# A change to a kernel

A Trainium2 kernel in Tile. Each change is traced through the code before it is run; then its result is given, and at the end why.

## The inputs

From the reference program:

~~~python
kernel_name = 'mk_conv_attn_hybrid_d4_conv_nhwc128_c1eae9'
~~~

The reference program's inputs, by name, type and shape:

~~~text
x: float32 [2, 64, 64, 128]
L0_conv_W_in: float32 [512, 128]
L0_conv_conv_w: float32 [256, 1, 3, 3]
L0_conv_conv_b: float32 [256]
L0_conv_x_proj_w: float32 [4, 40, 256]
L0_conv_dt_proj_w: float32 [4, 256, 8]
L0_conv_dt_proj_b: float32 [4, 256]
L0_conv_A_logs: float32 [1024, 16]
L0_conv_Ds: float32 [1024]
L0_conv_ln_w: float32 [256]
L0_conv_ln_b: float32 [256]
L0_conv_W_out: float32 [128, 256]
L1_conv_kernel: float32 [3, 3, 128, 128]
L1_conv_bias: float32 [128]
L1_conv_offset_w: float32 [3, 3, 128, 18]
L1_conv_offset_b: float32 [18]
L2_attn_W_in: float32 [128, 512]
L2_attn_W_delta: float32 [256, 256]
L2_attn_W_B: float32 [256, 256]
L2_attn_W_C: float32 [256, 256]
L2_attn_W_out: float32 [256, 128]
L2_attn_A: float32 [256, 256]
L2_attn_D: float32 [256]
L2_ffn_sigma: float32 [16]
L2_ffn_phi: float32 [4096, 16]
L2_ffn_M_u: float32 [4, 3, 128, 128]
L2_ffn_M_phi_plus: float32 [4, 16, 128, 128]
L2_ffn_M_phi_minus: float32 [4, 16, 128, 128]
L2_ffn_log_weights: float32 [4]
L2_ffn_gumbel: float32 [4]
L3_attn_Wq: float32 [128, 128]
L3_attn_bq: float32 [128]
L3_attn_Wk: float32 [128, 128]
L3_attn_bk: float32 [128]
L3_attn_Wv: float32 [128, 128]
L3_attn_bv: float32 [128]
L3_ffn_gate_w: float32 [64, 128]
L3_ffn_gate_b: float32 [64]
L3_ffn_weight1: float32 [64, 129, 512]
L3_ffn_weight2: float32 [64, 513, 128]
~~~

## The kernel

This version passes the check below. Parts that the changes do not touch are left out, as marked.

~~~python
from contextlib import ExitStack
import numpy as np
import concourse.bass as bass
import concourse.tile as tile
from concourse import mybir
from concourse.masks import make_identity
F32 = mybir.dt.float32
I32 = mybir.dt.int32
BF16 = mybir.dt.bfloat16
AF = mybir.ActivationFunctionType
ALU = mybir.AluOpType
AX = mybir.AxisListType
PSUM = bass.MemoryType.PSUM
DRAM = bass.MemoryType.DRAM
P = 128
B, HH, WW, C = 2, 64, 64, 128
L = HH * WW
NT = B * L // P
NTB = L // P
N = 512
# ... lines 21 to 25 left out
NPHI = PAD + L // 2
TS = 67
class Ctx:
    def __init__(self, tc, ins, pool):
        self.tc, self.nc, self.ins = tc, tc.nc, ins
        nc = tc.nc
        self.ident = pool.tile([P, P], F32, name="ident")
        make_identity(nc, self.ident)
# ... lines 34 to 41 left out
        at, n = PV[name]
        return self.pv[:, at : at + n]
    def r(self, name):
        at, n = RV[name]
        return self.rv[:, at : at + n]
    def copy(self, out, in_):
        self.turn ^= 1
        if self.turn:
            self.nc.vector.tensor_copy(out, in_)
        else:
            self.nc.scalar.copy(out, in_)
# ... lines 53 to 62 left out
def to_channels(k, ps, out, tile_of, n):
    for g in range(0, n, 4):
        pt = ps.tile([P, N], F32, name="pt", tag="ps")
        for j in range(4):
            k.nc.tensor.transpose(pt[:, j * P : (j + 1) * P], tile_of(g + j), k.ident)
        k.copy(out[:, g * P : (g + 4) * P], pt)
def layernorm(k, pool, ps, t0, n, tag, xn=None, xt=None):
# ... lines 70 to 77 left out
    def normalised(i):
        if xn is not None:
# ... lines 80 to 84 left out
    if xt is None:
# ... lines 86 to 114 left out
def layer0(k):
    tc, nc, ins, X = k.tc, k.nc, k.ins, k.X
    T = N
    NC = L // T
    with ExitStack() as es:
        enter = es.enter_context
        cst = enter(tc.tile_pool(name="l0c", bufs=1))
        big = enter(tc.tile_pool(name="l0b", bufs=1))
        dr = enter(tc.tile_pool(name="l0d", bufs=1, space=DRAM))
# ... lines 124 to 129 left out
        for a in (0, 32, 64):
            nc.vector.tensor_copy(sel[a : a + 16], k.ident[a : a + 16, a : a + 16].unsqueeze(2).to_broadcast([16, 16, P]))
# ... lines 132 to 139 left out
        for i in range(8):
            nc.vector.tensor_scalar(dd[:, i, :], k.ident, k.v("ds")[:, i : i + 1], None, ALU.mult)
        U = big.tile([P, 2, L], F32, name="U")
        Y = big.tile([P, 2, L], F32, name="Y")
        zs = dr.tile([2, P, B * L], F32, name="zs")
        for b in range(B):
            Xb = X[:, b * NTB : (b + 1) * NTB, :]
            with ExitStack() as e2:
                pre = e2.enter_context(tc.tile_pool(name=f"l0p{b}", bufs=1))
                wk = e2.enter_context(tc.tile_pool(name=f"l0w{b}", bufs=3))
                ps = e2.enter_context(tc.tile_pool(name=f"l0ps{b}", bufs=6, space=PSUM))
# ... lines 151 to 154 left out
                xt = pre.tile([P, L], F32, name="xt")
                to_channels(k, ps, xt, lambda i: Xb[:, i, :], NTB)
                groupnorm(k, pre, ps, gmat, xt, "gn")
                for h in range(2):
                    for q in range(8):
# ... lines 160 to 163 left out
                        nc.sync.dma_start(out=zs[h, :, b * L + q * N : b * L + (q + 1) * N], in_=z)
                dw = pre.tile([P, 18, P], F32, name="dw")
                for j in range(18):
                    nc.vector.tensor_scalar(dw[:, j, :], k.ident, k.v("conv_w")[:, j : j + 1], None, ALU.mult)
                for h in range(2):
                    xp = pre.tile([P, 66, 66], F32, name="xp", bufs=2)
                    zero_frame(nc, xp)
                    for q in range(8):
                        px = ps.tile([P, N], F32, name="px", tag="ps")
                        nc.tensor.matmul(px, w_in[:, h * P : (h + 1) * P], xt[:, q * N : (q + 1) * N], start=True, stop=True)
                        k.copy(xp[:, 1 + 8 * q : 9 + 8 * q, 1:65], px.rearrange("p (h w) -> p h w", w=WW))
# ... lines 175 to 180 left out
            with ExitStack() as e2:
                ch = e2.enter_context(tc.tile_pool(name=f"l0h{b}", bufs=2))
                sm = e2.enter_context(tc.tile_pool(name=f"l0s{b}", bufs=1))
                wk = e2.enter_context(tc.tile_pool(name=f"l0k{b}", bufs=3))
                bcp = e2.enter_context(tc.tile_pool(name=f"l0e{b}", bufs=2, space=DRAM))
                ps = e2.enter_context(tc.tile_pool(name=f"l0ys{b}", bufs=1, space=PSUM))
                pc_ = e2.enter_context(tc.tile_pool(name=f"l0yc{b}", bufs=1, space=PSUM))
                pa = e2.enter_context(tc.tile_pool(name=f"l0ya{b}", bufs=4, space=PSUM))
                py = e2.enter_context(tc.tile_pool(name=f"l0yp{b}", bufs=1, space=PSUM))
                stt = sm.tile([P, 16, 2], F32, name="stt")
                def prologue(kk, c, got):
                    uc = ch.tile([P, 2, T], F32, name="uc")
                    for h in range(2):
                        if kk % 2:
                            src = U[:, h, :].rearrange("p (g i w j) -> p w g j i", g=4, i=16, w=4)[:, c // 2, 2 * (c % 2) : 2 * (c % 2) + 2]
                            for g in range(2):
                                nc.scalar.copy(uc[:, h, g * 256 : (g + 1) * 256].rearrange("p (j i) -> p j i", j=16), src[:, g])
                        else:
                            src = U[:, h, (c // 2) * 1024 : (c // 2 + 1) * 1024].rearrange("p (i w j) -> p w i j", i=16, w=4)
                            for g in range(2):
                                nc.scalar.copy(uc[:, h, g * 256 : (g + 1) * 256].rearrange("p (i j) -> p i j", i=16), src[:, 2 * (c % 2) + g])
# ... lines 202 to 207 left out
                    nc.scalar.copy(xd, px)
# ... lines 209 to 211 left out
                    nc.scalar.copy(cs, xd[:80])
                    dt = ch.tile([P, 2, T], F32, name="dt")
                    du = ch.tile([P, 2, T], F32, name="du")
                    e = sm.tile([P, 2, T], F32, name="e")
                    u = sm.tile([P, 2, T], F32, name="u")
                    for h in range(2):
# ... lines 218 to 221 left out
                        if h == 0:
                            r = sm.tile([80, T], F32, name="r")
# ... lines 224 to 227 left out
                    nc.scalar.copy(cs[32:64], r[32:64])
                    nc.scalar.copy(cs[64:80], r[64:80])
# ... lines 230 to 235 left out
                    nc.scalar.copy(cs[64:80], r[64:80])
# ... lines 237 to 245 left out
                    got.append((uc, bc, cs, dt, du))
                todo = [(kk, ci) for kk in (0, 2, 1, 3) for ci in range(NC)]
                at = lambda i: (todo[i][0], NC - 1 - todo[i][1] if todo[i][0] >= 2 else todo[i][1])
                ready = []
                for _ in prologue(*at(0), ready):
# ... lines 251 to 259 left out
                def add_up(kk, c, yp):
                    for h in range(2):
# ... lines 262 to 264 left out
                        else:
                            o = Y[:, h, c * T : (c + 1) * T]
                            if kk == 0:
                                nc.scalar.copy(o, yp[:, h, :])
                            else:
                                nc.vector.tensor_tensor(o, yp[:, h, :], o, ALU.add)
                with tc.manual_schedule():
                    rows, pcn, last, save = spread(ready[0][1], 0), c_row(ready[0][2], 0), None, None
                    for it, (kk, ci) in enumerate(todo):
                        c = at(it)[1]
                        uc, bc, cs, dt, du = ready.pop()
                        steps = prologue(*at(it + 1), ready) if it + 1 < len(todo) else iter(())
                        s_ = slice(None, None, -1) if kk >= 2 else slice(None)
                        for n in range(16):
                            if n % 4 == 0:
                                br = rows
                            S = wk.tile([P, 2, T], F32, name="S", bufs=4)
# ... lines 282 to 287 left out
                            if save is not None:
                                nc.scalar.copy(*save)
                                save = None
                            if ci < NC - 1:
                                save = stt[:, n, :], (S[:, :, 0] if kk >= 2 else S[:, :, T - 1])
                            if n == 0:
                                if last is not None:
                                    add_up(*last)
# ... lines 296 to 298 left out
                                last = kk, c, yp
# ... lines 300 to 302 left out
                            if n == 14:
                                for _ in steps:
# ... lines 305 to 307 left out
                            elif ready:
                                pcn = c_row(ready[0][2], 0)
                            if n % 4 == 2:
                                if n < 14:
                                    rows = spread(bc, n // 4 + 1)
                                elif ready:
                                    rows = spread(ready[0][1], 0)
                            for h in range(2):
                                nc.tensor.matmul(yp[:, h, :], k.ident, M[:, h, :], start=False, stop=n == 15)
                    add_up(*last)
            with ExitStack() as e2:
                wk = e2.enter_context(tc.tile_pool(name=f"l0f{b}", bufs=2))
                ps = e2.enter_context(tc.tile_pool(name=f"l0fs{b}", bufs=6, space=PSUM))
                for q in range(8):
                    s = slice(q * N, (q + 1) * N)
                    zt = wk.tile([P, 2, N], F32, name="zt")
                    nc.sync.dma_start(out=zt, in_=zs[:, :, b * L + q * N : b * L + (q + 1) * N].rearrange("h p t -> p h t"))
# ... lines 325 to 346 left out
def zero_table(k, pool, table):
    nc = k.nc
    row = B * TS * 4
# ... lines 350 to 353 left out
def layer1(k, table):
    tc, nc, ins, X = k.tc, k.nc, k.ins, k.X
    with ExitStack() as es:
        enter = es.enter_context
        cst = enter(tc.tile_pool(name="l1c", bufs=1))
# ... lines 359 to 362 left out
        with ExitStack() as e2:
            pre = e2.enter_context(tc.tile_pool(name="l1p", bufs=1))
            ps = e2.enter_context(tc.tile_pool(name="l1ps", bufs=6, space=PSUM))
# ... lines 366 to 372 left out
            for b in range(B):
                xt = pre.tile([P, L], F32, name="xt1")
# ... lines 375 to 380 left out
                for g in range(0, NTB, 4):
                    pt = ps.tile([P, N], F32, name="pt1", tag="ps")
                    for j in range(4):
                        nc.tensor.transpose(pt[:, j * P : (j + 1) * P], xt[:, (g + j) * P : (g + j + 1) * P], k.ident)
                    k.copy(xk[:, g : g + 4, :].rearrange("p a c -> p (a c)"), pt)
# ... lines 386 to 392 left out
                ot = pre.tile([18, L], F32, name="ot1")
                for q in range(8):
# ... lines 395 to 398 left out
                    k.copy(ot[:, q * N : (q + 1) * N], po[:18, :])
                for g in range(0, NTB, 16):
                    pt = ps.tile([P, N], F32, name="pt2", tag="ps")
                    for j in range(16):
                        nc.tensor.transpose(pt[:, j * 18 : (j + 1) * 18], ot[:, (g + j) * P : (g + j + 1) * P], k.ident[:18, :18])
# ... lines 404 to 425 left out
            for b in range(B):
# ... lines 427 to 434 left out
        with ExitStack() as e2:
            gp = e2.enter_context(tc.tile_pool(name="l1g", bufs=3))
            wk = e2.enter_context(tc.tile_pool(name="l1w", bufs=2))
            ps = e2.enter_context(tc.tile_pool(name="l1gs", bufs=6, space=PSUM))
            po_ = e2.enter_context(tc.tile_pool(name="l1go", bufs=2, space=PSUM))
            for t in range(NT):
# ... lines 441 to 456 left out
                for g, n in ((0, 4), (4, 4), (8, 1)):
                    pv = ps.tile([P, N], F32, name="pv1", tag="ps")
                    for o in range(n):
                        for q in range(4):
                            nc.tensor.matmul(pv[:, o * P : (o + 1) * P], V[:, (g + o) * 4 + q, :], k.ident, start=q == 0, stop=q == 3)
                    nc.scalar.copy(vt[:, g * P : (g + n) * P], pv[:, : n * P])
# ... lines 463 to 467 left out
def norm_tokens(k, rs, sh):
    tc, nc, X = k.tc, k.nc, k.X
    with tc.tile_pool(name="l2n", bufs=1) as pre:
# ... lines 471 to 478 left out
def mixing_weights(k, dr, es):
    tc, nc, ins = k.tc, k.nc, k.ins
    wdr = dr.tile([4, 16, P, 2 * C], F32, name="wdr")
    mdr = dr.tile([4, P, 3 * C], F32, name="mdr")
    cst = es.enter_context(tc.tile_pool(name="f2c", bufs=1))
    wp = es.enter_context(tc.tile_pool(name="f2w", bufs=2))
    def work():
# ... lines 486 to 496 left out
        nc.vector.tensor_scalar(y4, y4, one[:, 1:2], None, ALU.mult)
        nc.vector.tensor_reduce(one[:, 0:1], y4, AX.X, ALU.max)
        nc.vector.tensor_scalar(h4, y4, one[:, 0:1], None, ALU.is_equal)
        nc.vector.tensor_copy(t4[:, 0:1], h4[:, 0:1])
        for i in range(1, 4):
            nc.vector.tensor_tensor(t4[:, i : i + 1], t4[:, i - 1 : i], h4[:, i : i + 1], ALU.max)
        for i in range(3, 0, -1):
            nc.vector.tensor_tensor(h4[:, i : i + 1], t4[:, i : i + 1], t4[:, i - 1 : i], ALU.subtract)
        nc.vector.tensor_tensor(w4, h4, y4, ALU.subtract)
        nc.vector.tensor_tensor(w4, w4, y4, ALU.add)
        sg = cst.tile([P, 16], F32, name="sg")
        rt = cst.tile([P, 16], F32, name="rt")
        iv = cst.tile([P, 16], F32, name="iv")
        src = k.r("sigma")
        for i in range(2):
            nc.scalar.activation(rt, src, AF.Sqrt)
            nc.vector.tensor_scalar(iv, rt, 1e-30, None, ALU.max)
            nc.vector.reciprocal(iv, iv)
            nc.vector.tensor_tensor(iv, iv, src, ALU.mult)
            nc.vector.tensor_tensor(iv, iv, rt, ALU.add)
            nc.vector.tensor_scalar(sg, iv, 0.5, None, ALU.mult)
            src = sg
        def segments(out, m):
            nc.vector.tensor_scalar(out[:, 3], m[:, 0], w4[:, 0:1], None, ALU.mult)
            for i in range(1, 4):
                nc.vector.scalar_tensor_tensor(out[:, 3 - i], m[:, i], w4[:, i : i + 1], out[:, 4 - i], ALU.mult, ALU.add)
        mu = cst.tile([P, 4, 3 * C], F32, name="mu")
        nc.sync.dma_start(out=mu.rearrange("d i (t e) -> d i t e", e=C), in_=ins["mu2"].rearrange("i t d e -> d i t e"))
        mus = cst.tile([P, 4, 3 * C], F32, name="mus")
        segments(mus, mu)
        nc.sync.dma_start(out=mdr.rearrange("g d e -> d g e"), in_=mus)
        for f in range(16):
            m = wp.tile([P, 4, 2, C], F32, name="m")
            nc.sync.dma_start(out=m[:, :, 0, :], in_=ins["mpp2"][:, f].rearrange("i d e -> d i e"))
            nc.sync.dma_start(out=m[:, :, 1, :], in_=ins["mpm2"][:, f].rearrange("i d e -> d i e"))
            s = wp.tile([P, 4, 2, C], F32, name="smf")
            segments(s, m)
            nc.vector.tensor_scalar(s, s, sg[:, f : f + 1], None, ALU.mult)
            w = wp.tile([P, 4, 2, C], F32, name="wf")
            nc.vector.tensor_tensor(w[:, :, 0], s[:, :, 0], s[:, :, 1], ALU.add)
            nc.vector.tensor_tensor(w[:, :, 1], s[:, :, 0], s[:, :, 1], ALU.subtract)
            nc.sync.dma_start(out=wdr[:, f].rearrange("g d e -> d g e"), in_=w.rearrange("d g l e -> d g (l e)"))
        return wdr, mdr
    return work
def layer2(k, x1, x3, rs, sh, wdr, mdr):
    tc, nc, ins = k.tc, k.nc, k.ins
    T = N
    NB = T // P
    NCH = L // T
    DG = 8
    NG = 256 // DG
    R = 4
    HKW = 2 * (13 * P + DW)
    with ExitStack() as es:
        enter = es.enter_context
        cst = enter(tc.tile_pool(name="l2c", bufs=1))
        gc = enter(tc.tile_pool(name="l2g", bufs=2))
        sm = enter(tc.tile_pool(name="l2s", bufs=1))
        rp = enter(tc.tile_pool(name="l2r", bufs=3))
        sp = enter(tc.tile_pool(name="l2h", bufs=3))
        zp = enter(tc.tile_pool(name="l2z", bufs=2))
        fp = enter(tc.tile_pool(name="l2f", bufs=3))
        ddr = enter(tc.tile_pool(name="l2d", bufs=2, space=DRAM))
        pa = enter(tc.tile_pool(name="l2pa", bufs=3, space=PSUM))
        pz_ = enter(tc.tile_pool(name="l2pz", bufs=1, space=PSUM))
# ... lines 562 to 568 stand in the diff
        w_o = cst.tile([P, 2, C], F32, name="w_o2")
        for dst, src in ((a_t, "a2"), (w_o, "w_out2")):
            nc.sync.dma_start(out=dst, in_=ins[src].rearrange("(a p) c -> p a c", p=P))
        state = cst.tile([P, 2, 256], F32, name="state")
        perm = cst.tile([P, 2, 64], F32, name="perm")
        for a in range(2):
            nc.vector.tensor_copy(perm[:, a, :], k.ident[:, a::2][:, ::-1])
        ur = cst.tile([P, 2, 16, C], F32, name="ur")
        hk = cst.tile([P, HKW], F32, name="hk")
        halo = cst.tile([P, 2], F32, name="halo")
        def chunk(x, b, c):
            t0 = b * L + c * T
            return x[t0 : t0 + T, :].rearrange("(i p) c -> p i c", p=P)
        def prologue(b, c, got):
            xi = sm.tile([P, NB, C], F32, name="xi", tag="s2")
            nc.sync.dma_start(out=xi, in_=chunk(x1, b, c))
            for _ in range(4):
                yield
            pt = ps.tile([P, N], F32, name="pt", tag="ps")
            for j in range(NB):
                i = b * NTB + c * NB + j
                o = sm.tile([P, C], F32, name="xn", bufs=2)
                nc.scalar.activation(o, xi[:, j, :], AF.Identity, bias=sh[:, i : i + 1], scale=rs[:, i : i + 1])
                nc.tensor.transpose(pt[:, j * P : (j + 1) * P], o, k.ident)
                yield
            xt = sm.tile([P, T], F32, name="xt2", tag="s2")
            nc.scalar.copy(xt, pt)
            xtd = ddr.tile([P, T], F32, name="xtd")
            nc.sync.dma_start(out=xtd, in_=xt)
            yield
            xs = sm.tile([P, 2, N], F32, name="xs", tag="s4")
            for h in range(2):
                px = ps.tile([P, N], F32, name="px2", tag="ps")
                nc.tensor.matmul(px, w_in[:, h * P : (h + 1) * P], xt, start=True, stop=True)
                yield
                nc.scalar.copy(xs[:, h, :], px)
            ea = cst.tile([P, 2, 256], F32, name="ea")
            g = gc.tile([P, 2, T], F32, name="g")
            cv = gc.tile([P, 2, T], F32, name="cv")
            drow = ddr.tile([256, T], F32, name="drow")
            for w_, what in (("w_delta2", 0), ("w_b2", 1), ("w_c2", 2)):
                w = cst.tile([P, 2, 256], F32, name="w")
                nc.sync.dma_start(out=w, in_=ins[w_].rearrange("(a p) c -> p a c", p=P))
                yield
                yield
                if what == 0:
                    pd = ps.tile([P, N], F32, name="pd0", tag="ps")
                    for i in range(2):
                        nc.tensor.matmul(pd[:, :256], xs[:, i, 0:1].to_broadcast([P, P]), w[:, i, :], start=i == 0, stop=i == 1)
                    yield
                    yield
                    nc.vector.tensor_tensor(ea, a_t, pd[:, :256].unsqueeze(1).to_broadcast([P, 2, 256]), ALU.mult)
                    yield
                    nc.scalar.activation(ea, ea, AF.Exp)
                for h in range(2):
                    pw = ps.tile([P, N], F32, name="pw2", tag="ps")
                    for i in range(2):
                        nc.tensor.matmul(pw, w[:, i, h * P : (h + 1) * P], xs[:, i, :], start=i == 0, stop=i == 1)
                    yield
                    yield
                    if what == 0:
                        d = sm.tile([P, N], F32, name="d", tag="s2")
                        nc.scalar.copy(d, pw)
                        nc.sync.dma_start(out=drow[h * P : (h + 1) * P, :], in_=d)
                    elif what == 1:
                        nc.vector.tensor_tensor(g[:, h, :], pw, xs[:, h, :], ALU.mult)
                    else:
                        nc.scalar.copy(cv[:, h, :], pw)
            got.append((xtd, g, cv, drow, ea))
        def epilogue(b, c, xtd, zd):
            def load_xt(q2):
                xt = sm.tile([P, 2 * P], F32, name="xt3", tag="s2")
# ... lines 641 to 643 left out
            y = sm.tile([P, NG * NB, DG], F32, name="y2", tag="s4")
# ... lines 645 to 648 left out
            for q2 in range(0, NB, 2):
                if q2 > 0:
                    xt = load_xt(q2)
                for _ in range(4):
# ... lines 653 to 657 left out
                zt = sm.tile([P, 2, 256], F32, name="zt2", tag="s2")
# ... lines 659 to 667 left out
                for q in range(2):
                    for h in range(2):
                        nc.tensor.transpose(pt[:, (2 * q + h) * P : (2 * q + h + 1) * P], zt[:, q, h * P : (h + 1) * P], k.ident)
                yield
                yt = sm.tile([P, 2, 2, P], F32, name="yt2", tag="s2")
                nc.scalar.copy(yt.rearrange("p q h t -> p (q h t)"), pt)
# ... lines 674 to 678 left out
                o = sm.tile([P, 2, C], F32, name="xo", tag="s2")
# ... lines 680 to 684 left out
                nc.sync.dma_start(out=chunk(x2, b, c)[:, q2 : q2 + 2, :], in_=o)
        def inputs(b, c, box):
            xu = sm.tile([P, NB, C], F32, name="xu", tag="s2b")
            nc.sync.dma_start(out=xu, in_=chunk(x2, b, c))
            for _ in range(4):
                yield
            st = sm.tile([P, NB, 6], F32, name="stf")
            mv = sm.tile([P, NB, 2], F32, name="mvf")
            v = sm.tile([P, NB, 4], F32, name="vf")
# ... lines 694 to 703 left out
            nc.vector.reciprocal(r, t)
            nc.gpsimd.tensor_tensor(t, r, r, ALU.mult)
            nc.gpsimd.tensor_tensor(t, t, va, ALU.mult)
            nc.gpsimd.tensor_scalar(t, t, -0.5, 1.5, ALU.mult, ALU.add)
            nc.gpsimd.tensor_tensor(r, r, t, ALU.mult)
            nc.gpsimd.tensor_tensor(m, mv[:, :, 0], r, ALU.mult)
            nc.gpsimd.tensor_scalar(m, m, -1.0, None, ALU.mult)
            yield
            yield
            for i in range(NB):
                if i % 2:
                    yield
                nc.scalar.activation(xu[:, i, :], xu[:, i, :], AF.Identity, bias=v[:, i, 3:4], scale=v[:, i, 1:2])
            yield
            pt = ps.tile([P, N], F32, name="ptf", tag="ps")
            for i in range(NB):
                nc.tensor.transpose(pt[:, i * P : (i + 1) * P], xu[:, i, :], k.ident)
            yield
            xc = sm.tile([P, 2 + T], F32, name="xc")
            if c == 0:
                nc.gpsimd.memset(xc[:, 0:2], 0.0)
            else:
                nc.scalar.copy(xc[:, 0:2], halo)
            nc.scalar.copy(xc[:, 2:], pt)
            nc.scalar.copy(halo, xc[:, T:])
            yield
            pr = ps.tile([P, 2, 2, C], F32, name="pr", tag="ps")
            for a in range(2):
                for i in range(NB):
                    nc.tensor.matmul(pr[64 - 64 * (i % 2) : 128 - 64 * (i % 2), a, i // 2, :], perm[:, a, :], xu[:, i, :], start=True, stop=True)
            yield
            nc.scalar.copy(ur[:, :, 2 * c : 2 * c + 2, :], pr)
            box["xc"] = xc
            yield
        def convolve(b, c, lo, hi, box):
            t0 = c * 256
            np_ = min(hi, 2 * c) - lo
            near = hi == 2 * c + 2
            seg = {0: 0, 1: 1, 2: 2, 3: 2}.get(c, 3)
            todo = [(f, o) for f in range(16) for o in range(2)]
            wh = (np_ - 1) * P + DW
            slots = min(4, HKW // wh)
            ds, ms = {}, {}
            def hslot(i):
                return hk[:, i % slots * wh : (i % slots + 1) * wh]
            def load_h(i):
                if np_ > 0 and i < len(todo):
                    row = ins["phi2"][todo[i][0], todo[i][1], 0:1]
                    at = t0 - (lo + np_ - 1) * P + PAD - P
                    nc.sync.dma_start(out=hslot(i), in_=bass.AP(row.tensor, row.offset + at, [[1, P], [1, wh]]))
            def load_d(i):
                if near and i < len(todo):
                    f, o = todo[i]
                    t = fp.tile([P, DW], F32, name="hd")
                    row = ins["phi2"][f, o, 0:1]
                    nc.sync.dma_start(out=t, in_=bass.AP(row.tensor, row.offset + PAD - P, [[1, P], [1, DW]]))
                    ds[i] = t
            def load_m(f):
                if f < 16:
                    ms[f] = fp.tile([P, 2, C], F32, name="mw", bufs=2)
                    nc.sync.dma_start(out=ms[f], in_=wdr[seg, f].rearrange("d (l e) -> d l e", e=C))
            load_m(0)
            for i in range(slots - 1):
                load_h(i)
            for i in range(2):
                load_d(i)
# ... lines 770 to 775 stand in the diff
            acc = box["acc"]
            full, late = [], []
# ... lines 778 to 788 stand in the diff
                    late.append((now[0], f, o, e))
            load_m(1)
            n4 = 0
            for ui, (f, o) in enumerate(todo):
                load_d(ui + 2)
                load_h(ui + slots - 1)
                mm = []
                for a in range(2):
                    par, at = (a, 1) if o == 0 else (1 - a, a)
                    mm += [(a, par, hslot(ui), lo + j, (np_ - 1 - j) * P + at, 256) for j in range(np_)]
                    if near:
                        mm += [(a, par, ds[ui], 2 * c, at, 256), (a, par, ds[ui], 2 * c + 1, at, 128)]
                while len(full) > 1:
                    yield 1
                    behind()
                pe = pf.tile([P, 2, 256], F32, name="pef")
                for i, (a, par, h, j, at, n) in enumerate(mm):
                    nc.tensor.matmul(pe[:, a, 256 - n :], ur[:, par, j, :], h[:, at : at + n], start=i == 0, stop=i + 1 == len(mm))
                    n4 += 1
                    if i + 1 == len(mm):
                        full.append((now[0], f, o, pe))
                    if n4 == 2:
                        n4 = 0
                        yield 2
                        behind()
# ... lines 814 to 832 stand in the diff
            yield
            xo = sm.tile([P, NB, C], F32, name="xf", tag="s2b")
            nc.sync.dma_start(out=xo, in_=chunk(x2, b, c))
            yield
            yield
            yield
            nc.vector.tensor_tensor(xo, pt.rearrange("p (a c) -> p a c", c=C), xo, ALU.add)
            nc.sync.dma_start(out=chunk(x3, b, c), in_=xo)
# ... lines 841 to 847 stand in the diff
                n = next(q[0], q)
                if n is not q:
# ... lines 850 to 860 stand in the diff
            i, r = divmod(r, 256 // R)
            if i < len(todo):
                row = rp.tile([P, R, T], F32, name="row")
                nc.sync.dma_start(out=row, in_=ready[i][3][r * R : (r + 1) * R, :].partition_broadcast(P))
                rows[i, r] = row
        def make_inputs(r):
            i, r = divmod(r, 256 // R)
            if i < len(todo):
                d = r * R
                gi, q = divmod(d, DG)
                if q == 0:
                    Ss[i, gi] = sp.tile([P, 2, DG, T], F32, name="S")
                S = Ss[i, gi][:, :, q : q + R, :]
                row, g, ea = rows[i, r], ready[i][1], ready[i][4]
                nc.gpsimd.tensor_tensor(S, row.unsqueeze(1).to_broadcast([P, 2, R, T]), g.unsqueeze(2).to_broadcast([P, 2, R, T]), ALU.mult)
                if todo[i][1] > 0:
                    if d in (0, 2 * DG):
                        m = slice(0, 256 - 2 * DG) if d == 0 else slice(256 - 2 * DG, 256)
                        nc.gpsimd.tensor_tensor(state[:, :, m], state[:, :, m], ea[:, :, m], ALU.mult)
                    nc.gpsimd.tensor_tensor(S[:, :, :, 0], S[:, :, :, 0], state[:, :, d : d + R], ALU.add)
        def contract(i, gi, zd):
            S, cv = Ss.pop((i, gi)), ready[i][2]
            yield
            yield
            for q2 in range(0, NB, 2):
                Z = pz_.tile([P, 2, DG, 32], F32, name="Z")
                for q in range(2):
                    for h in range(2):
                        for j in range(4):
                            s = slice((q2 + q) * P + 32 * j, (q2 + q) * P + 32 * j + 32)
                            nc.tensor.matmul(Z[32 * j : 32 * j + 32, q], cv[:, h, s], S[:, h, :, s], start=h == 0, stop=h == 1)
                    spent[0] += 3
                    yield
                    if q == 0:
                        yield
                ze = zp.tile([P, 2, 32, DG], F32, name="ze")
                nc.scalar.copy(ze.rearrange("p q t e -> p q e t"), Z)
                nc.sync.dma_start(out=zd[gi, q2 : q2 + 2].rearrange("q p t e -> p q (t e)"), in_=ze.rearrange("p q t e -> p q (t e)"))
                if q2 == 0:
                    yield
        with tc.manual_schedule():
            got = []
            for _ in prologue(*todo[0], got):
                pass
            ready[0] = got.pop()
# ... lines 906 to 912 stand in the diff
                if i + 1 < len(todo):
                    pro = prologue(*todo[i + 1], got)
                for gi in range(NG):
                    for j in range(DG):
                        d = gi * DG + j
                        r = i * (256 // R) + d // R
                        if d % R == 0:
                            load_row(r + 2)
                            make_inputs(r + 1)
                        S = Ss[i, gi]
                        row = rows[i, d // R]
                        for h in range(2):
                            dA = pa.tile([P, T], F32, name="dA2")
                            nc.scalar.activation(dA, row[:, j % R, :], AF.Exp, scale=a_t[:, h, d : d + 1])
                            s = S[:, h, j, :]
                            nc.vector.tensor_tensor_scan(s, dA, s, 0.0, ALU.mult, ALU.add)
                        if j == 2 and save is not None:
                            nc.scalar.copy(*save)
# ... lines 931 to 949 stand in the diff
                    zq.append(contract(i, gi, zd))
# ... lines 951 to 961 stand in the diff
        enter = es.enter_context
        cst = enter(tc.tile_pool(name="a3c", bufs=1))
        pool = enter(tc.tile_pool(name="a3p", bufs=2))
        wk = enter(tc.tile_pool(name="a3w", bufs=4))
        ps = enter(tc.tile_pool(name="a3ps", bufs=6, space=PSUM))
        pk = enter(tc.tile_pool(name="a3pk", bufs=2, space=PSUM))
        wq = cst.tile([P, C], F32, name="wq")
        nc.sync.dma_start(out=wq, in_=ins["wq3"])
        wkv = cst.tile([P, 2, C], F32, name="wkv")
        nc.sync.dma_start(out=wkv[:, 0, :], in_=ins["wk3"])
        nc.sync.dma_start(out=wkv[:, 1, :], in_=ins["wv3"])
        for b in range(B):
            xt = pool.tile([P, L], F32, name="xt3")
            layernorm(k, pool, ps, b * NTB, NTB, "ln3", xt=xt)
            qt = pool.tile([P, L], F32, name="qt")
            for q in range(8):
                s = slice(q * N, (q + 1) * N)
                pq = ps.tile([P, N], F32, name="pq3", tag="ps")
                nc.tensor.matmul(pq, wq, xt[:, s], start=True, stop=True)
                nc.scalar.activation(qt[:, s], pq, AF.Exp, bias=k.v("bq"))
            kvp = pk.tile([P, C], F32, name="kvp")
            for i in range(NTB):
                pkv = ps.tile([P, 2, C], F32, name="pkv", tag="ps")
                flat = pkv.rearrange("p a c -> p (a c)")
                nc.tensor.matmul(flat, xt[:, i * P : (i + 1) * P], wkv.rearrange("p a c -> p (a c)"), start=True, stop=True)
                kv = wk.tile([P, 2, C], F32, name="kv")
                nc.vector.tensor_tensor(kv.rearrange("p a c -> p (a c)"), flat, k.r("bkv"), ALU.add)
                nc.scalar.activation(kv[:, 0, :], kv[:, 0, :], AF.Exp)
                nc.tensor.matmul(kvp, kv[:, 0, :], kv[:, 1, :], start=i == 0, stop=i == NTB - 1)
            kvs = pool.tile([P, C], F32, name="kvs")
            nc.vector.tensor_copy(kvs, kvp)
            for g in range(0, NTB, 4):
                po = ps.tile([P, N], F32, name="po4", tag="ps")
                for j in range(4):
                    nc.tensor.matmul(po[:, j * P : (j + 1) * P], qt[:, (g + j) * P : (g + j + 1) * P], kvs, start=True, stop=True)
                o = X[:, b * NTB + g : b * NTB + g + 4, :]
                nc.vector.tensor_tensor(o, po.rearrange("p (a c) -> p a c", c=C), o, ALU.add)
def layer3f(k, out):
    tc, nc, ins, X = k.tc, k.nc, k.ins, k.X
    NE, EG, HF = 64, 8, 512
    with ExitStack() as es:
        enter = es.enter_context
        cst = enter(tc.tile_pool(name="m3c", bufs=1))
        wp1 = enter(tc.tile_pool(name="m3w1", bufs=4))
        G = cst.tile([P, L], F32, name="G3")
        xw = cst.tile([P, NE, 32], F32, name="xw")
        nc.gpsimd.memset(xw, 0.0)
        def load(pool, name, g):
            w = pool.tile([P, EG, HF], F32, name=name)
            nc.sync.dma_start(out=w, in_=ins[name][:, g * EG : (g + 1) * EG, :])
            return w
        w1 = {g: load(wp1, "w1", g) for g in range(4)}
        with ExitStack() as e2:
            pre = e2.enter_context(tc.tile_pool(name="m3p", bufs=1))
            ps = e2.enter_context(tc.tile_pool(name="m3ps", bufs=6, space=PSUM))
            pa = e2.enter_context(tc.tile_pool(name="m3pa", bufs=1, space=PSUM))
            xn = pre.tile([P, NT, C], F32, name="xn3")
            gw = pre.tile([P, B, P], F32, name="gw")
            nc.gpsimd.memset(gw, 0.0)
            for b in range(B):
                nc.scalar.dma_start(out=gw[:, b, b * NE : (b + 1) * NE], in_=ins["gate_w"])
            xts = []
            for b in range(B):
                xt = pre.tile([P, L], F32, name="xt4", bufs=2)
                layernorm(k, pre, ps, b * NTB, NTB, "ln4", xn=xn[:, b * NTB : (b + 1) * NTB, :], xt=xt)
                xts.append(xt)
            lg = pre.tile([P, L], F32, name="lg")
            for q in range(8):
                s = slice(q * N, (q + 1) * N)
                pl = ps.tile([P, N], F32, name="pl", tag="ps")
                for b in range(B):
                    nc.tensor.matmul(pl, gw[:, b, :], xts[b][:, s], start=b == 0, stop=b == B - 1)
# ... lines 1034 to 1038 left out
            sm = pre.tile([P, 4], F32, name="sm3")
            nc.vector.tensor_scalar(sm[:, 0:1], m8[:, 0:1], -1.0, None, ALU.mult)
            nc.scalar.activation(lg, lg, AF.Exp, bias=sm[:, 0:1], accum_out=sm[:, 1:2])
            nc.vector.reciprocal(sm[:, 2:3], sm[:, 1:2])
            nc.vector.scalar_tensor_tensor(G, lg, sm[:, 2:3], G, ALU.mult, ALU.mult)
# ... lines 1044 to 1046 left out
            for b in range(B):
                for i in range(NTB):
                    nc.tensor.matmul(pp[:, b * NE : (b + 1) * NE], xn[:, b * NTB + i, :], gt[:, i, b * NE : (b + 1) * NE], start=i == 0, stop=i == NTB - 1)
            nc.vector.tensor_copy(xw[:, :, 0:B], pp.rearrange("p (b e) -> p e b", b=B))
        cst2 = enter(tc.tile_pool(name="m3d", bufs=1))
# ... lines 1052 to 1062 left out
        wp2 = enter(tc.tile_pool(name="m3w2", bufs=3))
        wk = enter(tc.tile_pool(name="m3k", bufs=3))
        ph_ = enter(tc.tile_pool(name="m3ph", bufs=3, space=PSUM))
        pg_ = enter(tc.tile_pool(name="m3pg", bufs=2, space=PSUM))
        po_ = enter(tc.tile_pool(name="m3po", bufs=2, space=PSUM))
        pe_ = enter(tc.tile_pool(name="m3pe", bufs=1, space=PSUM))
        poe = pe_.tile([P, C], F32, name="poe")
        w2 = {g: load(wp2, "w2", g) for g in range(3)}
        for g in range(NE // EG):
            if g + 4 < NE // EG:
                w1[g + 4] = load(wp1, "w1", g + 4)
            ph = pg_.tile([P, EG, 4, B], F32, name="phid")
            for q in range(2):
# ... lines 1076 to 1079 left out
                k.copy(hs, pt)
                for j in range(4):
                    nc.tensor.matmul(ph[:, 4 * q : 4 * q + 4, j, :], hs[:, j * P : (j + 1) * P], sel8, start=True, stop=True)
            hid = wk.tile([P, EG, 4, B], F32, name="hid")
            nc.vector.tensor_tensor(hid, ph, b1[:, g * EG : (g + 1) * EG].unsqueeze(3).to_broadcast([P, EG, 4, B]), ALU.add)
            h = hz[g % 2]
            nc.scalar.activation(h[:, :, :, 0:B], hid, AF.Gelu)
# ... lines 1087 to 1094 left out
            k.copy(os, po)
            for q in range(2):
                nc.tensor.matmul(poe, sel2[:, 2 * g + q, :], os[:, q, :], start=g == 0 and q == 0, stop=g == NE // EG - 1 and q == 1)
        oe = cst2.tile([P, B, C], F32, name="oe")
        nc.gpsimd.memset(oe, 0.0)
        for b in range(B):
# ... lines 1101 to 1103 left out
        for b in range(B):
# ... lines 1105 to 1117 left out
def kernel_body(tc, ins, out, stages=STAGES):
    nc = tc.nc
    with ExitStack() as es:
        pool = es.enter_context(tc.tile_pool(name="top", bufs=1))
        dr = es.enter_context(tc.tile_pool(name="topd", bufs=1, space=DRAM))
# ... lines 1123 to 1128 left out
        if two or "0" in stages or "1" in stages:
            with tc.tile_pool(name="x01", bufs=1) as xp:
                k.X = xp.tile([P, NT, C], F32, name="X")
                move(nc, k.X, tokens(x))
                if "1" in stages:
                    table = dr.tile([B * TS * TS, 4 * C], F32, name="table")
# ... lines 1135 to 1147 left out
                x = dr.tile([B * L, C], F32, name="x1")
                move(nc, tokens(x), k.X)
        if two:
            x3 = dr.tile([B * L, C], F32, name="x3")
            layer2(k, x, x3, rs, sh, *weights)
            x = x3
        with tc.tile_pool(name="x3", bufs=1) as xp:
# ... lines 1155 to 1162 left out
def laid_out(i):
# ... lines 1164 to 1186 left out
    assert all(pv[n].shape[1] == w for n, (_, w) in PV.items())
    phi = np.zeros((16, 2, NPHI), np.float32)
    phi[:, :, PAD:] = np.asarray(i["L2_ffn_phi"]).reshape(L // 2, 2, 16).transpose(2, 1, 0)
    xp = np.zeros((256, 4, P), np.float32)
    rows = np.asarray(i["L0_conv_x_proj_w"]).transpose(2, 0, 1)
    for at in (0, 32, 64):
        xp[:, :, at : at + 16] = rows[:, :, 24:40]
    xp[:, :, 96:104] = rows[:, :, 0:8]
    xp[:, :, 112:128] = rows[:, :, 8:24]
# ... lines 1196 to 1204 left out
    token = np.arange(B * L).reshape(NT, P).T[:, :, None]
# ... lines 1206 to 1208 left out
    a = {
        "x": np.asarray(i["x"]).reshape(B * L, C),
# ... lines 1211 to 1242 left out
def kernel(**inputs):
    import concourse.bacc as _bacc
    from concourse.bass_utils import run_bass_kernel_spmd as _run
    nc = _bacc.Bacc("TRN2", target_bir_lowering=False, num_devices=1)
    arrays, ins = {}, {}
    for name, a in laid_out(inputs).items():
        arrays[f"in_{name}_dram"] = a
        ins[name] = nc.dram_tensor(f"in_{name}_dram", a.shape, mybir.dt.from_np(a.dtype), kind="ExternalInput").ap()
    out = nc.dram_tensor("out_0_dram", (B * L, C), F32, kind="ExternalOutput").ap()
# ... lines 1252 to 1254 left out
    return np.asarray(r.results[0]["out_0_dram"]).reshape(B, HH, WW, C)
~~~

## The check

Each version is built for the chip and then run in the instruction-level simulator with its race detector on. The run must end, and the outputs must be finite and agree with the reference within bounds. A version can fail by a data race, a semaphore race, a deadlock, NaN or inf, wrong values, a read of memory that it has not written, or a refusal by the build. The simulator fills memory that was never written with NaN and refuses most reads of bytes that still belong to an earlier tile. Tile gives a tile its slot at its first write; tiles of one tag take their slots in the order in which the code first writes them, while other ready work may be reordered; a deadlock over slots is found when the kernel is built.

## Change 1, to the kernel above

~~~diff
--- before.py
+++ after.py
@@ -562,7 +562,8 @@
         ps = enter(tc.tile_pool(name="l2ps", bufs=1, space=PSUM))
         pf = enter(tc.tile_pool(name="l2pf", bufs=2, space=PSUM))
         pc = enter(tc.tile_pool(name="l2pc", bufs=1, space=PSUM))
-        x2 = enter(tc.tile_pool(name="l2x", bufs=1, space=DRAM)).tile([B * L, C], F32, name="x2")
+        dr1 = enter(tc.tile_pool(name="l2x", bufs=1, space=DRAM))
+        x2 = dr1.tile([B * L, C], F32, name="x2")
         w_in = cst.tile([P, 512], F32, name="w_in2")
         nc.sync.dma_start(out=w_in, in_=ins["w_in2"])
         a_t = cst.tile([P, 2, 256], F32, name="a_t")
@@ -770,6 +771,8 @@
             yield
             yield
             yield
+            while near and "xc" not in box:
+                yield 5
             if "acc" not in box:
                 box["acc"] = pc.tile([P, 2, 256], F32, name="acc")
                 box["first"] = True
@@ -778,11 +781,11 @@
             def behind():
                 while late and now[0] > late[0][0]:
                     _, f, o, e = late.pop(0)
-                    nc.tensor.matmul(acc.rearrange("p a s -> p (a s)"), ms[f][:, o, :], e, start=box["first"], stop=False)
+                    nc.tensor.matmul(acc.rearrange("p a s -> p (a s)"), ms[f][:, o, :], e, start=box["first"], stop="whole" in box and (f, o) == todo[-1])
                     box["first"] = False
                     if o == 1:
                         load_m(f + 2)
-                while full and now[0] >= full[0][0] + 2:
+                while full and now[0] >= full[0][0] + 3:
                     _, f, o, pe = full.pop(0)
                     e = fp.tile([P, N], F32, name="e", bufs=2)
                     nc.scalar.copy(e, pe.rearrange("p a s -> p (a s)"))
@@ -814,19 +817,42 @@
             while full or late:
                 yield 4
                 behind()
-        def finish(b, c, box):
+        def partial(b, c, lo, hi):
+            box = {"whole": True}
+            yield from convolve(b, c, lo, hi, box)
+            e = fp.tile([P, N], F32, name="e", bufs=2)
+            nc.scalar.copy(e, box["acc"].rearrange("p a s -> p (a s)"))
+            part = dr1.tile([P, N], F32, name=f"part{b}_{c}_{lo}")
+            nc.sync.dma_start(out=part, in_=e)
+            boxes[b, c].setdefault("parts", []).append(part)
+            yield 1
+        def close(b, c, box):
             acc, xc = box["acc"], box["xc"]
-            mw = sm.tile([P, 3 * C], F32, name="mw3", tag="s2b")
-            nc.sync.dma_start(out=mw, in_=mdr[{0: 0, 1: 1, 2: 2, 3: 2}.get(c, 3)])
-            yield
-            yield
+            mw = fp.tile([P, N], F32, name="e", bufs=2)
+            nc.sync.dma_start(out=mw[:, : 3 * C], in_=mdr[{0: 0, 1: 1, 2: 2, 3: 2}.get(c, 3)])
+            yield 4
+            parts = []
+            for part in box.get("parts", ()):
+                parts.append(fp.tile([P, N], F32, name="e", bufs=2))
+                nc.sync.dma_start(out=parts[-1], in_=part)
             for a in range(2):
                 for i in range(3):
-                    nc.tensor.matmul(acc[:, a, :], mw[:, i * C : (i + 1) * C], xc[:, 2 + a - i : 2 + a - i + 511 : 2], start=False, stop=a == 1 and i == 2)
-            yield
-            o = sm.tile([P, T], F32, name="of", tag="s2b")
+                    nc.tensor.matmul(acc[:, a, :], mw[:, i * C : (i + 1) * C], xc[:, 2 + a - i : 2 + a - i + 511 : 2], start=False, stop=not parts and a == 1 and i == 2)
+            yield 4
+            for e in parts:
+                nc.tensor.matmul(acc.rearrange("p a s -> p (a s)"), k.ident, e, start=False, stop=e is parts[-1])
+            o = fp.tile([P, N], F32, name="e", bufs=2)
             nc.scalar.copy(o.rearrange("p (s a) -> p a s", a=2), acc)
-            yield
+            open_.pop()
+            od = ddr.tile([P, N], F32, name="od")
+            nc.sync.dma_start(out=od, in_=o)
+            yield 1
+            side.append(finish(b, c, od))
+        def finish(b, c, od):
+            o = sm.tile([P, N], F32, name="of", tag="s2")
+            nc.sync.dma_start(out=o, in_=od)
+            for _ in range(4):
+                yield
             pt = ps.tile([P, N], F32, name="pto", tag="ps")
             for i in range(NB):
                 nc.tensor.transpose(pt[:, i * P : (i + 1) * P], o[:, i * P : (i + 1) * P], k.ident)
@@ -841,7 +867,9 @@
             yield
         todo = [(b, c) for b in range(B) for c in range(NCH)]
         boxes = {i: {} for i in todo}
-        rows, Ss, ready, side, back = {}, {}, {}, [], []
+        rows, Ss, ready, side, back, open_ = {}, {}, {}, [], [], []
+        ahead = {(0, 1): [(6, 0, 4)], (0, 2): [(7, 0, 4)], (1, 0): [(7, 0, 2), (6, 0, 2)], (1, 1): [(5, 0, 4)], (1, 2): [(6, 2, 4)], (1, 4): [(7, 2, 4)]}
+        first = lambda b, c: 4 if (b, c) in ((0, 6), (0, 7), (1, 5), (1, 6), (1, 7)) else 0
         now, spent = [0], [0]
         def step(q):
             while q:
@@ -850,11 +878,16 @@
                     return n
                 q.pop(0)
         def outputs(b, c, xtd, zd):
+            box = boxes[b, c]
+            back.extend([convolve(b, c, first(b, c) if b == 0 else 2 * c, 2 * c + 2, box), close(b, c, box)])
+            back.extend(partial(b, *what) for what in ahead.get((b, c), ()))
+            if b == 1 and c + 1 < NCH:
+                back.append(convolve(b, c + 1, first(b, c + 1), 2 * c + 2, boxes[b, c + 1]))
             yield from epilogue(b, c, xtd, zd)
-            box = boxes[b, c]
-            back.extend([inputs(b, c, box), convolve(b, c, 0 if b == 0 else 2 * c, 2 * c + 2, box), finish(b, c, box)])
-            if b == 1 and c + 1 < NCH:
-                back.append(convolve(b, c + 1, 0, 2 * c + 2, boxes[b, c + 1]))
+            while open_:
+                yield
+            open_.append(box)
+            yield from inputs(b, c, box)
         def advance(q):
             q[:] = [gen for gen in q if next(gen, q) is not q]
         def load_row(r):
@@ -906,7 +939,7 @@
             for r in range(2):
                 load_row(r)
             make_inputs(0)
-            zq, save, want, credit = [], None, [], 0
+            zq, save, credit = [], None, 0
             for i, (b, c) in enumerate(todo):
                 _, g, cv, drow, ea = ready[i]
                 zd = ddr.tile([NG, NB, P, 32, DG], F32, name="zd")
@@ -931,19 +964,17 @@
                             save = None
                         advance(zq)
                         if gi == 1 and j == 4 and i > 0:
-                            want.append(outputs(*todo[i - 1], ready.pop(i - 1)[0], zd_))
+                            side.append(outputs(*todo[i - 1], ready.pop(i - 1)[0], zd_))
                         if gi == 12 and j == 0 and i + 1 < len(todo):
-                            want.append(pro)
-                        if want and not (back and back[0].gi_code is not convolve.__code__):
-                            side.append(want.pop(0))
+                            side.append(pro)
                         step(side)
                         if got:
                             ready[i + 1] = got.pop()
                         now[0] += 1
-                        credit = min(credit + 5.0, 5.0)
+                        credit = min(credit + 4.8, 4.8)
                         credit -= spent[0]
                         spent[0] = 0
-                        while credit > 0 and back and (not side or back[0].gi_code is convolve.__code__):
+                        while credit > 0 and back:
                             credit -= step(back) or 4
                     if c < NCH - 1:
                         save = state[:, :, gi * DG : (gi + 1) * DG], S[:, :, :, T - 1]
@@ -951,11 +982,13 @@
                 zd_ = zd
             while zq:
                 advance(zq)
-            last = todo[-1]
-            now[0] += 10
-            for gen in (epilogue(*last, ready[len(todo) - 1][0], zd_), *back, inputs(*last, boxes[last]), convolve(*last, 2 * NCH - 2, 2 * NCH, boxes[last]), finish(*last, boxes[last])):
-                for _ in gen:
-                    now[0] += 1
+            side.append(outputs(*todo[-1], ready[len(todo) - 1][0], zd_))
+            while side or back:
+                step(side)
+                now[0] += 1
+                credit = 5
+                while credit > 0 and back:
+                    credit -= step(back) or 4
 def layer3a(k):
     tc, nc, ins, X = k.tc, k.nc, k.ins, k.X
     with ExitStack() as es:
~~~

### Trace

1. The diff, hunk by hunk.
- @@562: the DRAM pool `l2x` gets the name `dr1`; `x2` is the same tile.
- @@770: a near `convolve` yields 5 until `xc` is in its box, before it takes `acc`.
- @@778: `stop` of the acc matmul; the pe copy is delayed from 2 to 3 counts of `now`.
- @@814: new `partial` (own acc, `fp` tile "e", DRAM `part…`). `finish` splits into `close` (tiles "e" of `fp`, `bufs=2`, acc, xc, DRAM `od`) and `finish` (`s2`, `s2b`, PSUM `ps`).
- @@841: `open_`, `ahead`, `first`.
- @@850: `outputs` queues back work first, then the epilogue, a gate on `open_`, then `inputs`.
- @@906, @@931, @@951: `want` goes; credit 4.8; a new tail loop.

2. `dr1` has `bufs=1`. Do the parts share one slot? Each is named `part{b}_{c}_{lo}`, and the passing code keeps `x = dr.tile(..., name="x1")` and `name="x3"` alive together in a `bufs=1` pool. Part names within one b: 0_6_0, 0_7_0, 1_7_0, 1_6_0, 1_5_0, 1_6_2, 1_7_2; all differ. Each part is written by a DMA in `partial` before any `close` reads it.

3. Do parts and `first` cover every block once? (0,6) and (0,7): part [0,4) from c=1 and c=2, then `lo=4`. (1,5): part [0,4), then 4..10. (1,6): [0,2) from c=0 and [2,4) from c=2, then 4..12. (1,7): [0,2) from c=0 and [2,4) from c=4, then 4..14. Each is whole. The columns of `ur` they read exist: a partial follows the near convolve of its own c in `back`, and that one waits for `"xc"`, which is set after the copy to `ur`. For (1,2), blocks 2 and 3 come from c=1.

4. Can `inputs(1,0)` overwrite `ur` while (0,7) still reads it? It sits behind `while open_: yield`, and `open_.pop()` comes in `close(0,7)` after its convolve. The same gate protects the single `xc`: `close` has issued its xc matmuls before the pop.

5. acc, pool `pc`, `bufs=1`. Back order for b=1, c: near convolve, close, partials, then `convolve(b, c+1, ...)`. `step` runs only the head. Close copies acc out before the next acc is first written; a partial copies its own. The far convolve for c+1 opens box acc with `first=True`, and near and close go on with `start=False`. In `partial` the box is `{"whole": True}`, and `todo` inside convolve is the local list of 32 pairs, so the last pair (15,1) stops. The Trainium skill's PSUM page asks for `first_mm` on the first matmul of a group, and each group has it.

6. Users of `sm` tags and `ps`: prologue, epilogue, inputs and finish all run through `side`, whose head alone is stepped, so `of` under `s2`, `xo` under `s2b` and the single `ps` slot are each finished with before the next generator. `close` takes no tile of `s2`, `s2b` or `ps`. `of` is [P,512] fp32, 2048 bytes, the size of `xi`; no SBUF growth. finish(i) is queued before outputs(i+2), so od(i) is read before od(i+2) is written.

7. Can the generators stall Python? `outputs(i)` waits on close(i-1), which depends only on `back`, advanced each step. Work per chunk: (0,5) is 2·12·32=768 matmuls, (0,7) 768, (1,6) 128+640=768. Credit is 4.8 less 12 spent per 8 steps, about 3.3, so 256 steps give about 845. The prologue is queued at step 96 and needs roughly 35 yields. It should be ready before `load_row` crosses into the next chunk. The tail loop runs until both queues are empty, including finishes appended by close.

8. Tag "e" of `fp`, `bufs=2`, in `close`. Convolve has emptied `full` and `late`, so all earlier e tiles have had their readers issued. Then, in code order:
- `mw = fp.tile([P, N], F32, name="e", bufs=2)` and its DMA: slot 0.
- `parts.append(fp.tile([P, N], F32, name="e", bufs=2))` and its DMA, once per part.
- six matmuls that read `mw`, then identity matmuls that read the parts, then `o`, another e.

With no part (0,0): mw, then o, two slots. With one part (0,6): mw slot 0, part slot 1, matmuls on mw, then o takes slot 0 after those readers. Both work.

9. With two parts, (1,6): `boxes[1,6]["parts"]` holds 1_6_0 and 1_6_2. mw takes slot 0, part 1_6_0 slot 1, and the DMA of 1_6_2 is the first write of a third e tile. Which reader has freed a slot? mw's readers are the six matmuls below that loop, and part 1_6_0's are the identity matmuls further below. None has been issued. (1,7) repeats this with 1_7_0 and 1_7_2.

10. Could the matmuls go first and free slot 0? They are on TensorE and need only mw and xc, so hardware queues alone would not form a cycle. Outside `manual_schedule`, ready work may be reordered: `w1[g + 4]` with `bufs=4` depends on exactly that. This code, however, is traced inside `with tc.manual_schedule():`, whose purpose is to hold the written order. The rest of this block never asks for more slots than its tags have: `while len(full) > 1` guards pef (2), `load_d(ui + 2)` keeps three of three hd tiles, `load_m(f + 2)` follows the last read of f, and `load_row(r + 2)` keeps three of three. The close of (1,6) is the first place needing three live tiles of two. Under written order, slot 0's release stands behind the allocation that needs it. Whether manual scheduling orders across engines or only within each is not printed.

11. Weighing. Accumulation, coverage, `ur`, `xc` and the DRAM parts close on their lines. What remains is the third "e" tile in `close(1,6)`, which waits for a release by matmuls written after it. Under program order the build should find a deadlock over slots; if cross-engine reordering is allowed there, nothing else found stops the version. The forecast is a deadlock reported at build, with notable doubt.

Verdict before the run: it deadlocks (chance of passing: 36 in 100).

### Result

The version passed the check. It also gave the right result on a Trainium2 chip.

## Why change 1 passed

A near version deadlocked:

~~~text
DeadlockException: Deadlock detected!
Tile xu_55609 (needed by I-55610, InstDMACopy from kernel.py::689) is waiting for a slot of tag 's2b' of pool 'l2s' (bufs=1); all of that tag's slots are held by of_55387.
Tile dA2_55684 (needed by I-55685, InstActivation from kernel.py::950) is waiting for a slot of tag 'dA2' (without tag= or offset=, a tile's tag is its name) of pool 'l2pa' (bufs=3); all of that tag's slots are held by dA2_55671, dA2_55674, dA2_55681.
If the tiles on a line above must be live at the same time, raise bufs= for their tag or give some of them another tag.
  line 1276, in kernel: with tile.TileContext(nc) as tc:
~~~

From that version to this one (the hunks that bear on the fault; 3 others are left out):

~~~diff
--- before.py
+++ after.py
@@ -829,23 +829,29 @@
         def close(b, c, box):
             acc, xc = box["acc"], box["xc"]
-            mw = sm.tile([P, 3 * C], F32, name="mw3", tag="s2b")
-            nc.sync.dma_start(out=mw, in_=mdr[{0: 0, 1: 1, 2: 2, 3: 2}.get(c, 3)])
-            es = []
+            mw = fp.tile([P, N], F32, name="e", bufs=2)
+            nc.sync.dma_start(out=mw[:, : 3 * C], in_=mdr[{0: 0, 1: 1, 2: 2, 3: 2}.get(c, 3)])
+            yield 4
+            parts = []
             for part in box.get("parts", ()):
-                es.append(fp.tile([P, N], F32, name="e", bufs=2))
-                nc.sync.dma_start(out=es[-1], in_=part)
-            yield 4
-            yield 4
-            for e in es:
-                nc.tensor.matmul(acc.rearrange("p a s -> p (a s)"), k.ident, e, start=False, stop=False)
+                parts.append(fp.tile([P, N], F32, name="e", bufs=2))
+                nc.sync.dma_start(out=parts[-1], in_=part)
             for a in range(2):
                 for i in range(3):
-                    nc.tensor.matmul(acc[:, a, :], mw[:, i * C : (i + 1) * C], xc[:, 2 + a - i : 2 + a - i + 511 : 2], start=False, stop=a == 1 and i == 2)
+                    nc.tensor.matmul(acc[:, a, :], mw[:, i * C : (i + 1) * C], xc[:, 2 + a - i : 2 + a - i + 511 : 2], start=False, stop=not parts and a == 1 and i == 2)
             yield 4
-            o = sm.tile([P, T], F32, name="of", tag="s2b")
+            for e in parts:
+                nc.tensor.matmul(acc.rearrange("p a s -> p (a s)"), k.ident, e, start=False, stop=e is parts[-1])
+            o = fp.tile([P, N], F32, name="e", bufs=2)
             nc.scalar.copy(o.rearrange("p (s a) -> p a s", a=2), acc)
-            side.append(finish(b, c, o))
-        def finish(b, c, o):
-            yield
+            open_.pop()
+            od = ddr.tile([P, N], F32, name="od")
+            nc.sync.dma_start(out=od, in_=o)
+            yield 1
+            side.append(finish(b, c, od))
+        def finish(b, c, od):
+            o = sm.tile([P, N], F32, name="of", tag="s2")
+            nc.sync.dma_start(out=o, in_=od)
+            for _ in range(4):
+                yield
             pt = ps.tile([P, N], F32, name="pto", tag="ps")
             for i in range(NB):
@@ -862,5 +868,5 @@
         todo = [(b, c) for b in range(B) for c in range(NCH)]
         boxes = {i: {} for i in todo}
-        rows, Ss, ready, side, back = {}, {}, {}, [], []
+        rows, Ss, ready, side, back, open_ = {}, {}, {}, [], [], []
         ahead = {(0, 1): [(6, 0, 4)], (0, 2): [(7, 0, 4)], (1, 0): [(7, 0, 2), (6, 0, 2)], (1, 1): [(5, 0, 4)], (1, 2): [(6, 2, 4)], (1, 4): [(7, 2, 4)]}
         first = lambda b, c: 4 if (b, c) in ((0, 6), (0, 7), (1, 5), (1, 6), (1, 7)) else 0
@@ -879,4 +885,7 @@
                 back.append(convolve(b, c + 1, first(b, c + 1), 2 * c + 2, boxes[b, c + 1]))
             yield from epilogue(b, c, xtd, zd)
+            while open_:
+                yield
+            open_.append(box)
             yield from inputs(b, c, box)
         def advance(q):
~~~

The nearest break is slot order in `close` and `finish`. The near version wrote `o = sm.tile([P, T], F32, name="of", tag="s2b")` in `close`, run from `back`, and left its transposes to a `finish` appended to `side`. The next `outputs` could already be in `side`, ahead of it, and reach `xu` with the same tag. The message says so: `xu_55609` waits for `s2b`, held by `of_55387`. The transposes of `xu` then precede, on TensorE, those that release `of`. The `dA2` wait is likely a consequence.

Here `close` puts its result in an "e" tile, copies it to DRAM `od`, and `finish` takes `of` under `s2` itself, inside `side`, where only the head runs. `while open_: yield` before `inputs` and `open_.pop()` after acc is copied out protect the single `xc`.

The third "e" tile of `close(1,6)` closes too. Its DMA waits for the six matmuls on `mw`. They need acc, `xc` and `mw`, not that DMA, and no printed TensorE instruction waiting on it precedes them. `o` then takes the slot freed by the first part's identity matmul. The rule is the check's: a slot is taken at first write, and tiles of one tag take their slots in the order in which the code first writes them. The pass agrees.

The trace in hindsight. The forecast was wrong. Steps 9 to 11 counted three live "e" tiles from Python order: `parts.append(fp.tile([P, N], F32, name="e", bufs=2))` stands before the matmuls on `mw`. Step 10 had noted that these need only `mw` and `xc` and that engine queues form no cycle, then let the name `manual_schedule` outweigh it, assuming one written order across engines. The stated rule orders first writes within a tag; `manual_schedule` holds the written order within each engine and leaves the engines free against each other. Drawing the waits shows DMA, then `mw` matmuls, then nothing back to the DMA.

Step 3 counted blocks correctly. Step 7's 128+640 is right as the work queued at (1,6): 128 near, 640 for `convolve` of (1,7) over 4..14. Step 6 named the single `side` queue that closes the near version's fault, and it rightly checked `od`, which is written in `back` and read in `side`.

To carry over. When a tag has fewer slots than tiles written ahead of their readers, draw the wait cycle through each engine's queue before calling a deadlock. A tile written by one generator and released by another queued later deserves that check first.
